# A change to a kernel

A Trainium2 kernel in Tile. Each change is traced through the code before it is run; then its result is given, and at the end why.

## The kernel

This version passes the check below. Lines that stand in the diff are not repeated here, as marked.

~~~python
from contextlib import ExitStack
import concourse.bass as bass
import concourse.tile as tile
# ... lines 4 to 9 stand in the diff
AF = mybir.ActivationFunctionType
ALU = mybir.AluOpType
AX = mybir.AxisListType
PSUM = bass.MemoryType.PSUM
DRAM = bass.MemoryType.DRAM
P = 128
# ... lines 16 to 22 stand in the diff
def kernel_body(
    ctx: ExitStack,
    tc: tile.TileContext,
    x: bass.AP,
    adjT: bass.AP,
    w0: bass.AP, w0T: bass.AP, a0: bass.AP,
    wnT: bass.AP, bn: bass.AP, wlT: bass.AP, bl: bass.AP,
    w2: bass.AP, w2T: bass.AP, a2: bass.AP,
    w3: bass.AP, w3T: bass.AP, a3: bass.AP,
    out: bass.AP,
):
    nc = tc.nc
    N, F = x.shape
    NT = (N + P - 1) // P
    NP = NT * P
    LAST = N - (NT - 1) * P
    FC = F // P
# ... lines 40 to 47 stand in the diff
    ident = const.tile([P, P], F32, name="ident")
    nc.gpsimd.memset(ident, 0.0)
    nc.gpsimd.affine_select(out=ident, in_=ident, compare_op=ALU.not_equal, fill=1.0, base=0,
                            pattern=[[-1, P]], channel_multiplier=1)
    upto = const.tile([P, P], BF, name="upto")
    nc.gpsimd.memset(upto, 1.0)
    nc.gpsimd.affine_select(out=upto, in_=upto, compare_op=ALU.is_ge, fill=0.0, base=0,
                            pattern=[[1, P]], channel_multiplier=-1)
    below = const.tile([P, P], BF, name="below")
    nc.gpsimd.memset(below, 1.0)
    nc.gpsimd.affine_select(out=below, in_=below, compare_op=ALU.is_gt, fill=0.0, base=0,
                            pattern=[[1, P]], channel_multiplier=-1)
    onecol = const.tile([P, 2 * P - 1], BF, name="onecol")
    nc.gpsimd.memset(onecol, 0.0)
    nc.gpsimd.memset(onecol[:, P - 1:P], 1.0)
# ... lines 63 to 78 stand in the diff
        return t0, nt, t0 * P, nt * P
    def load_nodes(dst, src, t0, nt, eng=None):
        eng = eng or nc.sync
        full = nt
        if src.shape[0] == N and t0 + nt == NT and LAST < P:
            full = nt - 1
            nc.gpsimd.memset(dst[:, full, :], 0.0)
            r0 = (NT - 1) * P
            for a, z in _row_pieces(LAST):
                eng.dma_start(out=dst[a:z, full, :], in_=src[r0 + a:r0 + z, :])
        if full:
            eng.dma_start(out=dst[:, :full, :],
                          in_=src[t0 * P:(t0 + full) * P, :].rearrange("(t p) f -> p t f", p=P))
    def store_nodes(dst, src, t0, nt):
        full = nt
        if dst.shape[0] == N and t0 + nt == NT and LAST < P:
            full = nt - 1
            r0 = (NT - 1) * P
            for a, z in _row_pieces(LAST):
                nc.sync.dma_start(out=dst[r0 + a:r0 + z, :], in_=src[a:z, full, :])
        if full:
            nc.sync.dma_start(out=dst[t0 * P:(t0 + full) * P, :].rearrange("(t p) f -> p t f", p=P),
                              in_=src[:, :full, :])
    def load_w(pool, src, name):
        t = pool.tile([P, FC, src.shape[1]], F32, name=name)
# ... lines 104 to 112 stand in the diff
        nc.scalar.activation(rs[:, :nt], mv[:, :nt, 1], AF.Sqrt, bias=eps)
        nc.vector.reciprocal(rs[:, :nt], rs[:, :nt])
        for s in range(nt):
            nc.vector.tensor_scalar(y[:, s, :], y[:, s, :], mv[:, s, 0:1], rs[:, s:s + 1],
                                    op0=ALU.subtract, op1=ALU.mult)
        store_nodes(dst, y, t0, nt)
# ... lines 119 to 144 stand in the diff
            wsb = load_w(wp, w, "wsb")
            wTsb = load_w(wp, wT, "wTsb")
            asb = load_w(wp, a, "asb")
            wa = wp.tile([P, FC, 2 * H], F32, name="wa")
            pa = ps.tile([P, FC, 2 * H], F32, name="pf")
            for c in range(FC):
                for k in range(FC):
# ... lines 152 to 158 stand in the diff
                load_nodes(xb, xin, t0, nt)
                for s in range(nt):
                    t = t0 + s
                    pt = ps.tile([P, FC, P], F32, name="pt")
                    for c in range(FC):
# ... lines 164 to 328 stand in the diff
                        nc.scalar.activation(e, e, AF.Exp)
                        nc.vector.scalar_tensor_tensor(y[:, s, :], y[:, s, :], 0.0, e,
                                                       op0=ALU.max, op1=ALU.add)
                        nc.vector.scalar_tensor_tensor(y[:, s, :], y[:, s, :], -1.0, xr[:, 0, :],
                                                       op0=ALU.add, op1=ALU.add)
# ... lines 334 to 363 stand in the diff
            nc.scalar.dma_start(out=bnb, in_=bn.to_broadcast([P, F]))
            blb = wp.tile([P, F], F32, name="blb")
            nc.scalar.dma_start(out=blb, in_=bl.to_broadcast([P, F]))
            for b in range(NB):
                t0, nt, i0, w_ = block(b)
                pct = ps.tile([P, BW], F32, name="pct", tag="pm")
                for t in range(NT):
# ... lines 371 to 377 stand in the diff
                                     start=True, stop=True)
                cnt = sp.tile([P, 3, BT], F32, name="cnt")
# ... lines 380 to 413 stand in the diff
                    for c in range(FC):
                        nc.tensor.matmul(pi, xT[:, c, :], wl[:, c, :], start=c == 0, stop=c == FC - 1)
                    xi = sp.tile([P, F], F32, name="xi")
                    nc.vector.tensor_tensor(xi, pi, blb, op=ALU.add)
                    nc.vector.scalar_tensor_tensor(xi, xi, 0.01, xi, op0=ALU.mult, op1=ALU.max)
                    pj = ps.tile([P, F], F32, name="pj", tag="pm")
                    for c in range(FC):
                        nc.tensor.matmul(pj, nb[:, c, s * P:(s + 1) * P], wn[:, c, :],
                                         start=c == 0, stop=c == FC - 1)
                    y = sp.tile([P, 1, F], F32, name="y")
                    xj = y[:, 0, :]
                    nc.vector.scalar_tensor_tensor(xj, pj, cnt[:, 1, s:s + 1], bnb,
                                                   op0=ALU.mult, op1=ALU.add)
# ... lines 427 to 433 stand in the diff
    sage(xs[0], xs[1])
    attention(2, xs[1], w2, w2T, a2, 8, 64, True, xs[2])
    attention(3, xs[2], w3, w3T, a3, 4, 128, True, out)
def _layout(inputs):
    import numpy as np
    def flat(v):
        return np.ascontiguousarray(v)
    def placed(a1, a2, heads, dim):
        m = np.zeros((heads * dim, 2 * heads), a1[0].dtype)
        for h in range(heads):
            m[h * dim:(h + 1) * dim, h] = a1[h]
            m[h * dim:(h + 1) * dim, heads + h] = a2[h]
        return m
    i = {k: np.asarray(v) for k, v in inputs.items()}
    d = {"x": flat(i["x"]), "adjT": flat(i["adj"].T)}
    w = i["L0_gnn_W"].transpose(1, 0, 2).reshape(512, 512)
    a = i["L0_gnn_a"]
    d["w0"], d["w0T"], d["a0"] = flat(w), flat(w.T), placed(a[:, :64], a[:, 64:], 8, 64)
    d["wnT"], d["bn"] = flat(i["L1_gnn_W_nb"].T), flat(i["L1_gnn_b_nb"]).reshape(1, 512)
    d["wlT"], d["bl"] = flat(i["L1_gnn_W_line"].T), flat(i["L1_gnn_b_line"]).reshape(1, 512)
    w, a = i["L2_gnn_W"], i["L2_gnn_a"][0]
    d["w2"], d["w2T"], d["a2"] = flat(w), flat(w.T), placed(a[:, :64], a[:, 64:], 8, 64)
    w, a = i["L3_gnn_W"], i["L3_gnn_a"][:, 0]
    d["w3"], d["w3T"], d["a3"] = flat(w), flat(w.T), placed([a[:128]] * 4, [a[128:]] * 4, 4, 128)
    return d
def kernel(**inputs):
    import concourse.bacc as _bacc
    from concourse.bass_utils import run_bass_kernel_spmd as _run
    nc = _bacc.Bacc("TRN2", target_bir_lowering=False, num_devices=1)
    arrays, args = {}, []
    for name, a in _layout(inputs).items():
        arrays[f"in_{name}_dram"] = a
        args.append(nc.dram_tensor(f"in_{name}_dram", a.shape, mybir.dt.from_np(a.dtype),
                                   kind="ExternalInput").ap())
    n, f = arrays["in_x_dram"].shape
    args.append(nc.dram_tensor("out_0_dram", (n, f), F32, kind="ExternalOutput").ap())
    with tile.TileContext(nc) as tc:
        kernel_body(tc, *args)
    r = _run(nc, [arrays], core_ids=[0])
    return r.results[0]["out_0_dram"]
~~~

## The check

Each version is built for the chip and then run in the instruction-level simulator with its race detector on. The run must end, and the outputs must be finite and agree with the reference within bounds. A version can fail by a data race, a semaphore race, a deadlock, NaN or inf, wrong values, a read of memory that it has not written, or a refusal by the build. The simulator fills memory that was never written with NaN and refuses most reads of bytes that still belong to an earlier tile. Tile gives a tile its slot at its first write; tiles of one tag take their slots in the order in which the code first writes them, while other ready work may be reordered; a deadlock over slots is found when the kernel is built.

## Change 1, to the kernel above

~~~diff
--- before.py
+++ after.py
@@ -4,6 +4,7 @@
 from concourse import mybir
 from concourse._compat import with_exitstack
 F32 = mybir.dt.float32
+F32R = mybir.dt.float32r
 BF = mybir.dt.bfloat16
 F8 = mybir.dt.float8e4
 I32 = mybir.dt.int32
@@ -16,7 +17,8 @@
 LN_EPS = 1e-5
 ALPHA = 0.2
 NEIGHBOURS = 64.0
-BIG = 1e30
+RCLAMP = 82.0
+STEP = float(2 ** 40)
 def _row_pieces(n):
     return [(0, n)] if n % 16 == 0 else [(0, n // 16 * 16), (n // 16 * 16, n)]
 @with_exitstack
@@ -40,8 +42,16 @@
     BT = 4
     BW = BT * P
     NB = (NT + BT - 1) // BT
-    WHW = 520
-    assert F == 512 and NT % 2 == 0 and NT <= P
+    NIB = 4
+    base, extra = divmod(NT, NIB)
+    IBS, t_ = [], 0
+    for b_ in range(NIB):
+        n_ = base + (b_ < extra)
+        IBS.append((t_, n_))
+        t_ += n_
+    IT = IBS[0][1]
+    IW = IT * P
+    assert F == 512 and NT <= P and IT <= 8
     const = ctx.enter_context(tc.tile_pool(name="const", bufs=1))
     dram = ctx.enter_context(tc.tile_pool(name="dram", bufs=1, space=DRAM))
     xs = [dram.tile([NP, F], F32, name=f"x{i}") for i in range(3)]
@@ -63,16 +73,23 @@
     onesb = const.tile([P, 1], BF, name="onesb")
     nc.gpsimd.memset(onesb, 0.0)
     nc.gpsimd.memset(onesb[:NT, :], 1.0)
-    thr = const.tile([P, 1], F32, name="thr")
-    nc.gpsimd.iota(thr, pattern=[[0, 1]], base=0, channel_multiplier=1,
-                   allow_small_or_imprecise_dtypes=True)
-    nc.vector.tensor_scalar(thr, thr, -0.5, NEIGHBOURS - 0.5, op0=ALU.mult, op1=ALU.add)
     eps = const.tile([P, 1], F32, name="eps")
     nc.gpsimd.memset(eps, LN_EPS)
-    rows = const.tile([P, NP], F32, name="rows")
-    nc.gpsimd.memset(rows, 0.0)
+    c1 = const.tile([P, 2, 4], F32, name="c1")
+    c1w = const.tile([P, 2, 2], F32, name="c1w")
+    c2 = const.tile([P, 2, 16], F32, name="c2")
+    iv = ident.rearrange("p (k c) -> p k c", c=32)
+    nc.vector.tensor_reduce(c1[:, 0, :], iv[:, :, 0:3], AX.X, ALU.add)
+    nc.vector.tensor_reduce(c1[:, 1, :], iv[:, :, 3:6], AX.X, ALU.add)
+    nc.vector.tensor_scalar(c1[:, 0, :], c1[:, 0, :], 2.0, None, op0=ALU.mult)
+    nc.vector.tensor_scalar(c1[:, 1, :], c1[:, 1, :], -2.0, None, op0=ALU.mult)
+    nc.vector.tensor_tensor(c1w, c1[:, :, 0:2], c1[:, :, 2:4], op=ALU.add)
+    iv = ident.rearrange("p (k c) -> p k c", c=8)
+    nc.vector.tensor_reduce(c2[:, 0, :], iv[:, :, 0:3], AX.X, ALU.add)
+    nc.vector.tensor_reduce(c2[:, 1, :], iv[:, :, 3:6], AX.X, ALU.add)
+    nc.vector.tensor_scalar(c2[:, 0, :], c2[:, 0, :], -1.0, None, op0=ALU.mult)
+    nc.vector.tensor_scalar(c2[:, 1, :], c2[:, 1, :], 2.0, None, op0=ALU.mult)
     mask = const.tile([P, NT, NP], F8, name="mask")
-    big = ctx.enter_context(tc.tile_pool(name="big", bufs=1))
     def block(b):
         t0 = b * BT
         nt = min(BT, NT - t0)
@@ -104,9 +121,9 @@
         nc.scalar.dma_start(out=t, in_=src.rearrange("(c p) m -> p c m", p=P))
         return t
     def layernorm_store(pool, y, t0, nt, dst):
-        st = pool.tile([P, BT, 6], F32, name="st")
-        mv = pool.tile([P, BT, 2], F32, name="mv")
-        rs = pool.tile([P, BT], F32, name="rs")
+        st = pool.tile([P, IT, 6], F32, name="st")
+        mv = pool.tile([P, IT, 2], F32, name="mv")
+        rs = pool.tile([P, IT], F32, name="rs")
         for s in range(nt):
             nc.vector.bn_stats(out=st[:, s, :], in_=y[:, s, :])
             nc.vector.bn_aggr(out=mv[:, s, :], in_=st[:, s, :])
@@ -119,26 +136,29 @@
     def build_mask():
         with tc.tile_pool(name="adj", bufs=2) as ap:
             if LAST < P:
-                nc.gpsimd.memset(mask[:, NT - 1, :], -0.5)
+                nc.gpsimd.memset(mask[:, NT - 1, :], 0.0)
             if N < NP:
-                nc.gpsimd.memset(mask[:, :, N:NP], -0.5)
+                nc.gpsimd.memset(mask[:, :, N:NP], 0.0)
             for t in range(NT):
                 n = P if t < NT - 1 else LAST
                 raw = ap.tile([P, N], I32, name="raw")
                 for a, z in _row_pieces(n):
                     nc.sync.dma_start(out=raw[a:z, :], in_=adjT[t * P + a:t * P + z, :])
-                nc.vector.tensor_scalar(mask[:n, t, :N], raw[:n, :], 0.0, 0.5, op0=ALU.is_gt,
-                                        op1=ALU.subtract, saturate=False)
+                nc.vector.tensor_scalar(mask[:n, t, :N], raw[:n, :], 0.0, None, op0=ALU.is_gt,
+                                        saturate=False)
     def attention(li, xin, w, wT, a, H, D, elu, dst):
-        D1 = D + 1
-        wide = D == P
-        ncol = H * D1
-        assert ncol <= WHW and D * H == F
-        wh = big.tile([P, NT, WHW], F32, name="wh", tag="big")
-        whv = wh[:, :, :ncol].rearrange("p t (h e) -> p t h e", h=H)
-        fc = colp.tile([P, NT, 2 * H], F32, name="fc")
-        nf2 = colp.tile([P, NT, H], F32, name="nf2")
-        cs = colp.tile([P, WHW], F32, name="cs")
+        HG = H // 2
+        HS = P // D
+        R8 = 8 * H
+        vd = dram.tile([NP, F], F32, name=f"v{li}")
+        rd = dram.tile([H, NP], F32, name=f"r{li}")
+        sden = colp.tile([P, NT, 88], BF, name="sden")
+        qc = colp.tile([P, NT, H], F32, name="qc")
+        rc = colp.tile([P, NT, H], F32, name="rc")
+        sc = colp.tile([P, NT, H], F32, name="sc")
+        bi = colp.tile([P, NT, H], F32, name="bi")
+        te = colp.tile([P, NT, 2, H], F32, name="te")
+        meanb = colp.tile([P, F], F32, name="meanb")
         with tc.tile_pool(name="pro_w", bufs=1) as wp, \
                 tc.tile_pool(name="pro", bufs=2) as pp, \
                 tc.tile_pool(name="pro_ps", bufs=2, space=PSUM) as ps:
@@ -152,7 +172,10 @@
                     nc.tensor.matmul(pa[:, c, :], wTsb[:, k, c * P:(c + 1) * P], asb[:, k, :],
                                      start=k == 0, stop=k == FC - 1)
             nc.vector.tensor_copy(wa, pa)
-            nc.gpsimd.memset(whv[:, :, :, D:D1], 1.0)
+            nc.gpsimd.memset(sden, 0.0)
+            fc = wp.tile([P, NT, 2 * H], F32, name="fc")
+            dc = wp.tile([P, NT, H], F32, name="dc")
+            xsum = wp.tile([P, FC, NT], F32, name="xsum")
             for b in range(NB):
                 t0, nt, _, _ = block(b)
                 xb = pp.tile([P, BT, F], F32, name="xb")
@@ -164,165 +187,173 @@
                         nc.tensor.transpose(pt[:, c, :], xb[:, s, c * P:(c + 1) * P], ident)
                     xT = pp.tile([P, FC, P], F32, name="xT")
                     nc.scalar.copy(xT, pt)
+                    n = P if t < NT - 1 else LAST
+                    nc.vector.tensor_reduce(xsum[:, :, t], xT[:, :, :n], AX.X, ALU.add)
+                    pf = ps.tile([P, 2 * H], F32, name="pf")
+                    for c in range(FC):
+                        nc.tensor.matmul(pf, xT[:, c, :], wa[:, c, :],
+                                         start=c == 0, stop=c == FC - 1)
                     pw = ps.tile([P, H, D], F32, name="pw")
-                    pf = ps.tile([P, 2 * H], F32, name="pf")
                     for c in range(FC):
                         nc.tensor.matmul(pw.rearrange("p h d -> p (h d)"), xT[:, c, :], wsb[:, c, :],
                                          start=c == 0, stop=c == FC - 1)
-                    for c in range(FC):
-                        nc.tensor.matmul(pf, xT[:, c, :], wa[:, c, :],
-                                         start=c == 0, stop=c == FC - 1)
-                    nc.vector.tensor_copy(whv[:, t, :, :D], pw)
                     nc.scalar.copy(fc[:, t, :], pf)
-        f1 = fc[:, :, :H]
-        f2 = fc[:, :, H:]
-        nc.vector.tensor_scalar(nf2, f2, ALPHA - 1.0, None, op0=ALU.mult)
-        if li == 0:
-            build_mask()
-        with tc.tile_pool(name="gm", bufs=1) as gp, \
-                tc.tile_pool(name="gacc", bufs=2) as ga, \
-                tc.tile_pool(name="gps", bufs=2, space=PSUM) as ps:
-            lo = gp.tile([P, H], F32, name="lo")
-            nc.vector.tensor_reduce(lo, f2.rearrange("p t h -> p h t"), AX.X, ALU.min)
-            pl = ps.tile([P, P], F32, name="pl", tag="pg")
-            nc.tensor.transpose(pl[:H, :], lo, ident)
-            lo1 = gp.tile([P, 1], F32, name="lo1")
-            nc.vector.memset(lo1, 0.0)
-            nc.vector.tensor_reduce(lo1[:H, :], pl[:H, :], AX.X, ALU.min)
-            pb = ps.tile([P, H], F32, name="pb", tag="pg")
-            nc.tensor.matmul(pb, lo1.to_broadcast([P, P]), ident[:, :H], start=True, stop=True)
-            lom = gp.tile([P, 1, H], F32, name="lom")
-            nc.vector.tensor_scalar(lom[:, 0, :], pb, -1.0, None, op0=ALU.add)
-            up = gp.tile([P, NT, H], F32, name="up")
-            nc.vector.tensor_tensor(up, f2, lom.to_broadcast([P, NT, H]), op=ALU.subtract)
-            nc.vector.tensor_scalar(up, up, 2.0, None, op0=ALU.mult)
-            sel = gp.tile([P, 2, P], F32, name="sel")
-            nc.gpsimd.memset(sel, 0.0)
-            nc.gpsimd.memset(sel[:, 0, 2 * H:2 * H + 1], 1.0)
-            nc.gpsimd.memset(sel[:LAST, 1, 2 * H:2 * H + 1], 1.0)
-            half = (ncol + 1) // 2
-            for c0, c1 in ((0, half), (half, ncol)):
-                pc = ps.tile([P, 512], F32, name="pc", tag="pg")
-                for t in range(NT):
-                    nc.tensor.matmul(pc[:, :c1 - c0], sel[:, int(t == NT - 1), :], wh[:, t, c0:c1],
-                                     start=t == 0, stop=t == NT - 1)
-                nc.scalar.copy(cs[:, c0:c1], pc[:, :c1 - c0])
-            g = gp.tile([P, NT, H], F32, name="g")
-            for h in range(H):
-                acc = ga.tile([P, NP], F32, name="acc")
-                for t in range(NT):
-                    u = up[:, t, h:h + 1]
-                    if t == 0:
-                        nc.vector.tensor_scalar(acc, mask[:, t, :], u, None, op0=ALU.mult)
-                    else:
-                        nc.vector.scalar_tensor_tensor(acc, mask[:, t, :], u, acc,
-                                                       op0=ALU.mult, op1=ALU.max)
-                for b in range(NB):
-                    t0, nt, i0, _ = block(b)
-                    pg = ps.tile([P, BT, P], F32, name="pg", tag="pg")
-                    for s in range(nt):
-                        nc.tensor.transpose(pg[:, s, :], acc[:, i0 + s * P:i0 + (s + 1) * P], ident)
-                    nc.vector.tensor_reduce(g[:, t0:t0 + nt, h], pg[:, :nt, :], AX.X, ALU.max)
-            K = 2 * H + 1
-            cr = gp.tile([P, NT, K], F32, name="cr")
-            nc.vector.tensor_scalar(cr[:, :, 2 * H], g[:, :, 0], 0.0, None, op0=ALU.is_le)
-            nc.vector.tensor_tensor(g, g, lom.to_broadcast([P, NT, H]), op=ALU.add)
-            nc.vector.tensor_scalar(cr[:, :, :H], f1, 1.0 - ALPHA, None, op0=ALU.mult)
-            v = cr[:, :, H:2 * H]
-            nc.vector.tensor_tensor(v, f1, g, op=ALU.add)
-            nc.vector.tensor_scalar(v, v, ALPHA - 1.0, 0.0, op0=ALU.mult, op1=ALU.min)
-            nc.vector.scalar_tensor_tensor(v, g, -ALPHA, v, op0=ALU.mult, op1=ALU.add)
+                    nc.scalar.activation(dc[:, t, :], fc[:, t, H:], AF.Exp, scale=ALPHA)
+                    vt = pp.tile([P, H, D], F32, name="vt")
+                    nc.vector.tensor_tensor(vt, pw, dc[:, t, :].rearrange("p (h e) -> p h e", e=1)
+                                            .to_broadcast([P, H, D]), op=ALU.mult)
+                    nc.sync.dma_start(out=vd[t * P:(t + 1) * P, :],
+                                      in_=vt.rearrange("p h d -> p (h d)"))
+            if li == 0:
+                build_mask()
+            f1 = fc[:, :, :H]
+            f2 = fc[:, :, H:]
+            nc.vector.tensor_scalar(rc, f1, RCLAMP, -RCLAMP, op0=ALU.min, op1=ALU.max)
+            nc.scalar.activation(rc, rc, AF.Exp, scale=ALPHA - 1.0)
             for b in range(NB):
                 t0, nt, i0, w_ = block(b)
-                pr = ps.tile([P, BW], F32, name="pr", tag="pg")
-                for s in range(nt):
-                    nc.tensor.transpose(pr[:K, s * P:(s + 1) * P], cr[:, t0 + s, :], ident)
-                nc.scalar.copy(rows[:K, i0:i0 + w_], pr[:K, :w_])
+                pr = ps.tile([P, BW], F32, name="pr", tag="pt")
+                for s in range(nt):
+                    nc.tensor.transpose(pr[:H, s * P:(s + 1) * P], rc[:, t0 + s, :], ident)
+                rr = pp.tile([H, BW], F32, name="rr")
+                nc.scalar.copy(rr[:, :w_], pr[:H, :w_])
+                nc.sync.dma_start(out=rd[:, i0:i0 + w_], in_=rr[:, :w_])
+            nc.scalar.activation(qc, f2, AF.Exp, scale=1.0 - ALPHA)
+            nc.vector.tensor_scalar(sc.bitcast(I32), qc.bitcast(I32), 0x7F800000, None,
+                                    op0=ALU.bitwise_and)
+            nc.vector.reciprocal(sc, sc)
+            nc.vector.tensor_scalar(sc, sc, STEP, None, op0=ALU.mult)
+            nc.vector.scalar_tensor_tensor(bi, qc, -1.0, sc, op0=ALU.mult, op1=ALU.mult)
+            pieces = sden[:, :, :R8].rearrange("p t (h c) -> p t h c", c=8)
+            rest = wp.tile([P, NT, H], F32, name="rest")
+            for c0 in (0, 3):
+                if c0:
+                    nc.vector.tensor_tensor(dc, dc, qc, op=ALU.mult)
+                nc.vector.tensor_copy(pieces[:, :, :, c0], dc)
+                nc.vector.tensor_tensor(rest, dc, pieces[:, :, :, c0], op=ALU.subtract)
+                nc.vector.tensor_copy(pieces[:, :, :, c0 + 1], rest)
+                nc.vector.tensor_tensor(rest, rest, pieces[:, :, :, c0 + 1], op=ALU.subtract)
+                nc.vector.tensor_copy(pieces[:, :, :, c0 + 2], rest)
+            xm = wp.tile([P, FC], F32, name="xm")
+            nc.vector.tensor_reduce(xm, xsum, AX.X, ALU.add)
+            pm = ps.tile([P, F], F32, name="pm", tag="pw")
+            for c in range(FC):
+                nc.tensor.matmul(pm, xm[:, c:c + 1].to_broadcast([P, P]), wsb[:, c, :],
+                                 start=c == 0, stop=c == FC - 1)
+            nc.scalar.mul(meanb, pm, 1.0 / N)
+            for b in range(NB):
+                t0, nt, i0, w_ = block(b)
+                ptd = ps.tile([P, BW], F32, name="ptd", tag="pw")
+                for t in range(NT):
+                    nc.tensor.matmul(ptd[:R8, :w_], sden[:, t, :R8], mask[:, t, i0:i0 + w_],
+                                     start=t == 0, stop=t == NT - 1)
+                tsb = pp.tile([P, BW], F32, name="tsb")
+                nc.scalar.copy(tsb[:R8, :w_], ptd[:R8, :w_])
+                pte = ps.tile([P, BT, 2, H], F32, name="pte", tag="pf")
+                for s in range(nt):
+                    nc.tensor.matmul(pte[:, s, :, :], tsb[:R8, s * P:(s + 1) * P], c2[:R8, :, :H],
+                                     start=True, stop=True)
+                nc.vector.tensor_copy(te[:, t0:t0 + nt, :, :], pte[:, :nt, :, :])
         with tc.tile_pool(name="at_t", bufs=6) as tp, \
-                tc.tile_pool(name="at_b", bufs=2) as bp, \
+                tc.tile_pool(name="at_y", bufs=3) as yp, \
+                tc.tile_pool(name="at_v", bufs=4) as vp, \
+                tc.tile_pool(name="at_r", bufs=6) as rp, \
                 tc.tile_pool(name="at_h", bufs=1) as hp, \
                 tc.tile_pool(name="at_s", bufs=2) as sp, \
-                tc.tile_pool(name="at_po", bufs=2, space=PSUM) as pop, \
-                tc.tile_pool(name="at_pb", bufs=2, space=PSUM) as pbp:
-            units = [(b, h) for b in range(NB) for h in range(H)]
-            nbank = 2 if wide else 1
-            per = BT // nbank
-            bc, po, hb = {}, {}, {}
-            def broadcast(k):
-                b, h = units[k]
-                _, _, i0, w_ = block(b)
-                both = []
-                for r, name in ((h, "fb"), (H + h, "vb")):
-                    pbt = pbp.tile([P, BW], F32, name="pbt")
-                    nc.tensor.matmul(pbt[:, :w_], ident[:, r:r + 1].to_broadcast([P, P]),
-                                     rows[:, i0:i0 + w_], start=True, stop=True)
-                    sb = bp.tile([P, BW], F32, name=name)
-                    nc.scalar.copy(sb[:, :w_], pbt[:, :w_])
-                    both.append(sb)
-                bc[k] = both
-            def exponent(k, pr):
-                b, h = units[k]
-                _, _, _, w_ = block(b)
-                fb, vb = bc[k]
-                t = tp.tile([P, 2, BW], F32, name="t")
-                for q in range(2):
-                    j = 2 * pr + q
-                    nc.vector.scalar_tensor_tensor(t[:, q, :w_], fb[:, :w_], nf2[:, j, h:h + 1], vb[:, :w_],
-                                                   op0=ALU.max, op1=ALU.add)
-                return t
-            def exponential(k, pr, t):
-                b, h = units[k]
-                _, _, i0, w_ = block(b)
-                nc.vector.scalar_tensor_tensor(t[:, :, :w_], mask[:, 2 * pr:2 * pr + 2, i0:i0 + w_], BIG,
-                                               t[:, :, :w_], op0=ALU.mult, op1=ALU.min)
-                for q in range(2):
-                    j = 2 * pr + q
-                    nc.scalar.activation(t[:, q, :w_], t[:, q, :w_], AF.Exp, bias=f2[:, j, h:h + 1])
-            def product(k, pr, t):
-                b, h = units[k]
-                _, nt, i0, w_ = block(b)
-                if pr == 0:
-                    po[k] = pop.tile([P, nbank, 512], F32, name="po")
-                o = po[k]
-                for q in range(2):
-                    j = 2 * pr + q
-                    for s in range(nt):
-                        n, m = divmod(s, per)
-                        nc.tensor.matmul(o[:, n, m * D1:(m + 1) * D1], t[:, q, s * P:(s + 1) * P],
-                                         whv[:, j, h, :], start=(j == 0 and m == 0), stop=False,
-                                         skip_group_check=True)
-                if pr == NT // 2 - 1:
-                    for s in range(nt):
-                        n, m = divmod(s, per)
-                        nc.tensor.matmul(o[:, n, m * D1:(m + 1) * D1],
-                                         rows[:, i0 + s * P:i0 + (s + 1) * P],
-                                         cs[:, h * D1:(h + 1) * D1], start=False, stop=True,
-                                         skip_group_check=True)
-                    normalise(k)
-            def normalise(k):
-                b, h = units[k]
-                _, nt, _, _ = block(b)
-                o = po.pop(k)
-                if h == 0:
-                    hb[b] = hp.tile([P, BT, F], F32, name="hb")
-                rec = sp.tile([P, BT, 1], F32, name="rec")
-                for n in range(nbank):
-                    m = min(per, nt - n * per)
-                    if m <= 0:
+                tc.tile_pool(name="at_po", bufs=1, space=PSUM) as pop, \
+                tc.tile_pool(name="at_pd", bufs=1, space=PSUM) as pdp, \
+                tc.tile_pool(name="at_ps", bufs=2, space=PSUM) as ps:
+            def unit(ib, g, hb, nbt):
+                t0, nt = IBS[ib]
+                i0, wi = t0 * P, nt * P
+                half = (nt + 1) // 2 * P
+                cuts = ((0, half), (half, wi))
+                heads = list(range(g * HG, (g + 1) * HG))
+                rb = []
+                for h in heads:
+                    r_ = rp.tile([P, IW], F32, name="rb")
+                    nc.gpsimd.dma_start(out=r_[:, :wi], in_=rd[h:h + 1, i0:i0 + wi].to_broadcast([P, wi]))
+                    rb.append(r_)
+                po = pop.tile([P, 2, 2, 512], F32, name="po")
+                pd = pdp.tile([P, 2, 512], F32, name="pd")
+                seen = set()
+                def den(j, y):
+                    for c, (a_, z) in enumerate(cuts):
+                        for k, h in enumerate(heads):
+                            kk = k if HG == 4 else k + 2 * (j % 2)
+                            nc.tensor.matmul(pd[32 * kk:32 * kk + 32, c, :z - a_],
+                                             sden[:, j, 8 * h:8 * h + 32], y[:, k, a_:z],
+                                             start=(kk, c) not in seen, stop=j >= NT - (2 if HG == 2 else 1))
+                            seen.add((kk, c))
+                late = []
+                for j in range(NT):
+                    vj = vp.tile([P, 256], F32, name="vj")
+                    nc.sync.dma_start(out=vj, in_=vd[j * P:(j + 1) * P, g * 256:(g + 1) * 256])
+                    ts = []
+                    y = yp.tile([P, HG, IW], BF, name="y")
+                    for k, h in enumerate(heads):
+                        t = tp.tile([P, IW], F32, name="t")
+                        nc.vector.scalar_tensor_tensor(t[:, :wi], rb[k][:, :wi], qc[:, j, h:h + 1],
+                                                       mask[:, j, i0:i0 + wi], op0=ALU.max, op1=ALU.mult)
+                        nc.scalar.activation(y[:, k, :wi], t[:, :wi], AF.Sigmoid,
+                                             bias=bi[:, j, h:h + 1], scale=sc[:, j, h:h + 1])
+                        ts.append(t)
+                    for s in range(2):
+                        for c, (a_, z) in enumerate(cuts):
+                            for m in range(HS):
+                                k = s * HS + m
+                                nc.tensor.matmul(po[m * D:(m + 1) * D, s, c, :z - a_],
+                                                 vj[:, k * D:(k + 1) * D], ts[k][:, a_:z],
+                                                 start=j == 0, stop=j == NT - 1)
+                    late.append((j, y))
+                    if j % 2:
                         continue
-                    ov = o[:, n, :m * D1].rearrange("p (m e) -> p m e", m=m)
-                    s0 = n * per
-                    nc.vector.reciprocal(rec[:, s0:s0 + m, :], ov[:, :, D:D1])
-                    nc.vector.tensor_tensor(hb[b][:, s0:s0 + m, h * D:(h + 1) * D], ov[:, :, :D],
-                                            rec[:, s0:s0 + m, :].to_broadcast([P, m, D]), op=ALU.mult)
-                if h == H - 1:
-                    finish(b)
-            def finish(b):
-                t0, nt, _, _ = block(b)
-                y = hb.pop(b)
+                    while len(late) > 1:
+                        den(*late.pop(0))
+                while late:
+                    den(*late.pop(0))
+                ob = sp.tile([P, 2, IW], F32, name="ob", bufs=1)
+                db = sp.tile([P, IW], F32, name="db", bufs=1)
+                for c, (a_, z) in enumerate(cuts):
+                    nc.vector.tensor_copy(ob[:, 0, a_:z], po[:, 0, c, :z - a_])
+                    nc.scalar.copy(ob[:, 1, a_:z], po[:, 1, c, :z - a_])
+                for c, (a_, z) in enumerate(cuts):
+                    nc.scalar.copy(db[:, a_:z], pd[:, c, :z - a_])
+                pe = ps.tile([P, IT, 2, HG], F32, name="pe", tag="pq")
+                cc = c1 if HG == 4 else c1w
+                for s in range(nt):
+                    nc.tensor.matmul(pe[:, s, :, :], db[:, s * P:(s + 1) * P], cc, start=True, stop=True)
+                e = sp.tile([P, IT, 2, HG], F32, name="e2")
+                nc.vector.tensor_tensor(e[:, :nt], pe[:, :nt], te[:, t0:t0 + nt, :, g * HG:(g + 1) * HG],
+                                        op=ALU.add)
+                rec = sp.tile([P, IT, HG], F32, name="rec")
+                nc.vector.tensor_tensor(rec[:, :nt], e[:, :nt, 0, :], rc[:, t0:t0 + nt, g * HG:(g + 1) * HG],
+                                        op=ALU.mult)
+                nc.vector.tensor_tensor(rec[:, :nt], rec[:, :nt], e[:, :nt, 1, :], op=ALU.add)
+                if g == 0:
+                    nc.vector.tensor_scalar(nbt[:, :nt, :], rec[:, :nt, 0:1], 0.0, None, op0=ALU.is_equal)
+                nc.vector.tensor_tensor(rec[:, :nt], rec[:, :nt], nbt[:, :nt, :].to_broadcast([P, nt, HG]),
+                                        op=ALU.add)
+                nc.vector.reciprocal(rec[:, :nt], rec[:, :nt])
+                for s0 in range(0, nt, 2):
+                    m = min(2, nt - s0)
+                    pt = ps.tile([P, 2, HG, D], F32, name="pt", tag="pq")
+                    ptv = pt.rearrange("p m h d -> p m (h d)")
+                    for s in range(m):
+                        for k in range(2):
+                            nc.tensor.transpose(ptv[:, s, k * P:(k + 1) * P],
+                                                ob[:, k, (s0 + s) * P:(s0 + s + 1) * P], ident)
+                    nc.vector.tensor_tensor(
+                        hb[:, s0:s0 + m, g * 256:(g + 1) * 256].rearrange("p m (h d) -> p m h d", h=HG),
+                        pt[:, :m], rec[:, s0:s0 + m, :].rearrange("p m (h e) -> p m h e", e=1)
+                        .to_broadcast([P, m, HG, D]), op=ALU.mult)
+            def finish(ib, y, nbt):
+                t0, nt = IBS[ib]
                 for s in range(nt):
                     xr = sp.tile([P, 1, F], F32, name="xr")
                     load_nodes(xr, xin, t0 + s, 1, nc.gpsimd)
+                    nc.vector.scalar_tensor_tensor(y[:, s, :], meanb, nbt[:, s, :], y[:, s, :],
+                                                   op0=ALU.mult, op1=ALU.add)
                     if elu:
                         e = sp.tile([P, F], F32, name="e")
                         nc.vector.tensor_scalar(e, y[:, s, :], 0.0, None, op0=ALU.min)
@@ -334,30 +365,29 @@
                     else:
                         nc.vector.tensor_tensor(y[:, s, :], y[:, s, :], xr[:, 0, :], op=ALU.add)
                 layernorm_store(sp, y, t0, nt, dst)
-            steps = [(k, pr) for k in range(len(units)) for pr in range(NT // 2)]
-            held = {}
-            broadcast(0)
-            for n in range(len(steps) + 4):
-                if n < len(steps):
-                    k, pr = steps[n]
-                    if pr == NT // 4 and k + 1 < len(units):
-                        broadcast(k + 1)
-                    held[n] = exponent(k, pr)
-                if 0 <= n - 1 < len(steps):
-                    exponential(*steps[n - 1], held[n - 1])
-                if 0 <= n - 4:
-                    product(*steps[n - 4], held.pop(n - 4))
+            for ib in range(NIB):
+                hb = hp.tile([P, IT, F], F32, name="hb")
+                nbt = sp.tile([P, IT, 1], F32, name="nbt")
+                for g in range(2):
+                    unit(ib, g, hb, nbt)
+                finish(ib, hb, nbt)
     def sage(xin, dst):
-        xa = big.tile([P, NT, F], F32, name="xa", tag="big")
+        xld = dram.tile([NP, F], F32R, name="xl")
         with tc.tile_pool(name="sg_w", bufs=1) as wp, \
                 tc.tile_pool(name="sg", bufs=2) as sp, \
                 tc.tile_pool(name="sg_k", bufs=3) as kp, \
+                tc.tile_pool(name="sg_l", bufs=4) as lp, \
                 tc.tile_pool(name="sg_n", bufs=1) as np_, \
                 tc.tile_pool(name="sg_ps", bufs=2, space=PSUM) as ps, \
                 tc.tile_pool(name="sg_pn", bufs=1, space=PSUM) as pn:
-            for b in range(NB):
-                t0, nt, _, _ = block(b)
-                load_nodes(xa[:, t0:t0 + nt, :], xin, t0, nt)
+            xh = wp.tile([P, NT, F], F32R, name="xh")
+            for t in range(NT):
+                xt = lp.tile([P, 1, F], F32, name="xt")
+                load_nodes(xt, xin, t, 1)
+                nc.vector.tensor_copy(xh[:, t, :], xt[:, 0, :])
+                xl = lp.tile([P, F], F32R, name="xl0")
+                nc.vector.tensor_tensor(xl, xt[:, 0, :], xh[:, t, :].bitcast(F32), op=ALU.subtract)
+                nc.sync.dma_start(out=xld[t * P:(t + 1) * P, :], in_=xl)
             wn = load_w(wp, wnT, "wn")
             wl = load_w(wp, wlT, "wl")
             bnb = wp.tile([P, F], F32, name="bnb")
@@ -371,7 +401,7 @@
                     nc.tensor.matmul(pct[:, :w_], onecol[:, P - 1 - t:2 * P - 1 - t],
                                      mask[:, t, i0:i0 + w_], start=t == 0, stop=t == NT - 1)
                 ct = sp.tile([P, BW], BF, name="ct")
-                nc.vector.tensor_scalar(ct[:, :w_], pct[:, :w_], P / 2.0, None, op0=ALU.add)
+                nc.vector.tensor_copy(ct[:, :w_], pct[:, :w_])
                 pcn = ps.tile([P, BT], F32, name="pcn", tag="pm")
                 for s in range(nt):
                     nc.tensor.matmul(pcn[:, s:s + 1], ct[:, s * P:(s + 1) * P], onesb,
@@ -380,34 +410,42 @@
                 nc.vector.tensor_scalar(cnt[:, 0, :nt], pcn[:, :nt], NEIGHBOURS, 1.0,
                                         op0=ALU.min, op1=ALU.max)
                 nc.vector.reciprocal(cnt[:, 1, :nt], cnt[:, 0, :nt])
-                nc.vector.tensor_scalar(cnt[:, 2, :nt], pcn[:, :nt], 0.0, None, op0=ALU.is_gt)
+                nc.vector.tensor_scalar(cnt[:, 2, :nt], pcn[:, :nt], 0.0, None, op0=ALU.is_gt,
+                                        saturate=False)
                 pnb = [pn.tile([P, BW], F32, name=f"pnb{c}") for c in range(FC)]
                 def kept(t):
                     pk = ps.tile([P, BW], F32, name="pk")
                     nc.tensor.matmul(pk[:, :w_], upto, mask[:, t, i0:i0 + w_], start=True, stop=False)
                     nc.tensor.matmul(pk[:, :w_], below[:, t:t + 1].to_broadcast([P, P]), ct[:, :w_],
                                      start=False, stop=True)
-                    kt = kp.tile([P, BW], F32, name="kt")
-                    nc.vector.scalar_tensor_tensor(kt[:, :w_], pk[:, :w_], thr, mask[:, t, i0:i0 + w_],
+                    kt = kp.tile([P, BW], F32R, name="kt")
+                    nc.vector.scalar_tensor_tensor(kt[:, :w_], pk[:, :w_], NEIGHBOURS, mask[:, t, i0:i0 + w_],
                                                    op0=ALU.is_le, op1=ALU.mult)
-                    nc.scalar.activation(kt[:, :w_], kt[:, :w_], AF.Relu, scale=2.0)
                     return kt
+                def low(t):
+                    xl = lp.tile([P, F], F32R, name="xl1")
+                    nc.sync.dma_start(out=xl, in_=xld[t * P:(t + 1) * P, :])
+                    return xl
                 ahead = [kept(0), kept(1)]
                 for t in range(NT):
                     kt = ahead.pop(0)
+                    xl = low(t)
                     if t + 2 < NT:
                         ahead.append(kept(t + 2))
                     for c in range(FC):
-                        nc.tensor.matmul(pnb[c][:, :w_], xa[:, t, c * P:(c + 1) * P], kt[:, :w_],
-                                         start=t == 0, stop=t == NT - 1)
+                        nc.tensor.matmul(pnb[c][:, :w_], xh[:, t, c * P:(c + 1) * P], kt[:, :w_],
+                                         start=t == 0, stop=False)
+                        nc.tensor.matmul(pnb[c][:, :w_], xl[:, c * P:(c + 1) * P], kt[:, :w_],
+                                         start=False, stop=t == NT - 1)
                 nb = np_.tile([P, FC, BW], F32, name="nb")
                 for c in range(FC):
                     nc.scalar.copy(nb[:, c, :w_], pnb[c][:, :w_])
                 for s in range(nt):
-                    xt = xa[:, t0 + s, :]
+                    xt = lp.tile([P, 1, F], F32, name="xt")
+                    load_nodes(xt, xin, t0 + s, 1)
                     pt = ps.tile([P, FC, P], F32, name="pt", tag="pm")
                     for c in range(FC):
-                        nc.tensor.transpose(pt[:, c, :], xt[:, c * P:(c + 1) * P], ident)
+                        nc.tensor.transpose(pt[:, c, :], xt[:, 0, c * P:(c + 1) * P], ident)
                     xT = sp.tile([P, FC, P], F32, name="xT")
                     nc.scalar.copy(xT, pt)
                     pi = ps.tile([P, F], F32, name="pi", tag="pm")
@@ -427,7 +465,7 @@
                     nc.vector.scalar_tensor_tensor(xj, xj, 0.01, xj, op0=ALU.mult, op1=ALU.max)
                     nc.vector.scalar_tensor_tensor(xj, xj, cnt[:, 2, s:s + 1], xi,
                                                    op0=ALU.mult, op1=ALU.add)
-                    nc.vector.tensor_tensor(xj, xj, xt, op=ALU.add)
+                    nc.vector.tensor_tensor(xj, xj, xt[:, 0, :], op=ALU.add)
                     layernorm_store(sp, y, t0 + s, 1, dst)
     colp = ctx.enter_context(tc.tile_pool(name="cols", bufs=1))
     attention(0, x, w0, w0T, a0, 8, 64, False, xs[0])
~~~

### Trace

1. The hunks, in order.
- Header: adds `F32R`, `RCLAMP`, `STEP`; drops `BIG`.
- Blocks: `IBS`, `IT`, `IW`, with `NIB = 4`.
- Constants: `thr`, `rows` and the pool `big` go; `c1`, `c1w`, `c2` are built from `ident`.
- `layernorm_store`: `st`, `mv`, `rs` are sized by `IT`.
- `build_mask`: the mask becomes 0/1, with pads 0.
- Attention prologue: DRAM `vd`, `rd`; SBUF `sden`, `qc`, `rc`, `sc`, `bi`, `te`, `meanb`; PSUM tags `pf`, `pt`, `pw`.
- Attention main: `unit`, `den`, `finish`; PSUM `po`, `pd`, tag `pq`.
- `sage`: `xh`, `xl`, `kt` and the DRAM tile `xld` are `F32R`; two new `nc.sync` DMAs touch `xld`; `ct` and `kept` follow the 0/1 mask.

The value of `N` is not printed, so no SBUF total can be formed. NT = 22 serves only as an example: `IBS` = (0,6), (6,6), (12,5), (17,5), `IW` = 768.

2. Removed code. All waits are generated by Tile, so no written wait leaves with it. The removed loop `for c0, c1 in ...` would have shadowed the new constant `c1` inside `attention`; with it gone, `cc = c1 if HG == 4 else c1w` sees the tile.

3. PSUM banks. Prologue: `pf` (64 fp32 at most, `pte` included), `pt` and `pw` (512 fp32 each), two buffers each, 6 banks. Main: `po` [2,2,512] is 4 banks, `pd` is 2, and `pq` is 2 × 1, since `pt` is 2·HG·D = 512 fp32. The total is exactly 8. The cuts are at most 512 wide because `IT <= 8`; for nt = 5 they are (0,384) and (384,640).

4. Accumulation groups. With D = 64, `po[m*D:(m+1)*D, s, c]` opens two groups per bank, on partitions 0–63 and 64–127. The Trainium skill, "PSUM — Partial Sum Buffer", states that a starting matmul clears the bits only on the quadrants it writes, so these groups are independent. In `den` with HG = 4, kk = 0..3 starts at j = 0. With HG = 2, j = 0 starts kk 0 and 1, j = 1 starts kk 2 and 3, and j = 20, 21 stop them. All 128 partitions of `pd` are written before `db` copies them. The vector copy reads `po` banks 0–1 and the scalar copy reads banks 2–3, which are disjoint.

5. Slots. Does `y` (3 buffers) lock up?
- j = 0: `late` = [0].
- j = 1: [0,1], then `continue`.
- j = 2: the third tile is written, and `den` runs for 0 and 1.
- j = 3: [2,3]. j = 4: [2,3,4], then two are drained.
- j = 21: [20,21], drained by `while late`.

The peak is 3. `t` holds 4 of 6 per j. `rb` holds 4 of 6; the next unit's last two loads wait for readers in the previous unit, and those need nothing later from the gpsimd queue. `kt` has one popped and two ahead, 3 of 3. No cycle forms.

6. First writes. `sden` is cleared by `nc.gpsimd.memset(sden, 0.0)`, and its widest read is 8·7 + 32 = 88 columns, its full width. `xsum`, `fc`, `dc` and `vd` are written for every t. `rd` and `te` are written for every block. `nbt[:, :nt]` is written at g = 0 before its first read. `hb[:, :nt]` gets columns 0–255 at g = 0 and 256–511 at g = 1. `build_mask()` runs in layer 0 before the `ptd` matmuls read `mask`. No unwritten byte is read.

7. Attention values. exp(leaky(f1+f2)) = e^f1 · d · max(r, q), with d = e^(0.2·f2), q = e^(0.8·f2) and r = e^(−0.8·f1); e^f1 cancels in the softmax. `sc` is a power of two, so `sc·t + bi` is exactly 0 at t = q and y = 0.5. At t = r > q the argument is at least 2^17 and y = 1. A masked entry gives about −2^40 and y = 0.
- `c1` weights rows 32k+0..2 by 2 and rows 32k+3..5 by −2.
- `c2` weights rows 8k+0..2 by −1 and rows 8k+3..5 by 2.
- So e0 = 2Σd·y − Σd, the sum of d where r > q.
- And e1 = 2Σdq − 2Σdq·y, the sum of dq where q ≥ r.

`rec` = r·e0 + e1 is the denominator. A node without neighbours, pad nodes included, gives 0, so `nbt` = 1, the reciprocal is 1 and `meanb` is added. The algebra holds and stays finite for moderate f2.

8. Sage values. `pct` is now the plain count per tile, at most 128, which bf16 holds exactly. `pk` is the inclusive prefix count, and `is_le NEIGHBOURS` times `mask` keeps the first 64. `pnb[c]` starts at t = 0 on the `xh` matmul and stops at t = NT−1 on the `xl` matmul. `xh + xl` rebuilds x, so the sum matches the old one.

9. DMA operands, by queue and dtype.
- `vd` store and `vj` load: F32 to F32 on sync, plain copies.
- `rd` store: F32 to F32 on sync.
- `rb`: a broadcast source on gpsimd, F32 to F32.
- `xld = dram.tile([NP, F], F32R, name="xl")`, written by `nc.sync.dma_start(out=xld[t * P:(t + 1) * P, :], in_=xl)`, with `xl` an `F32R` tile.
- `low`: `xl = lp.tile([P, F], F32R, name="xl1")`, then `nc.sync.dma_start(out=xl, in_=xld[...])`.

Are the last two plain copies, given that both sides carry the same dtype name? The Trainium skill, "DMA: Bandwidth & Descriptors", states that a float32r source is read as float32, so a float32r destination always counts as a cast. It further states that a cast during DMA is limited to the GpSimd software path, and that this is enforced at build time. Both DMAs have an `F32R` destination, neither applies `.bitcast(F32)`, and both are issued from `nc.sync`, the hardware path. The first is met at t = 0 of the load loop in `sage`. This is an operand that the queue does not allow, whatever the schedule.

10. Remaining operands. `pd[96:128]` is a column tile at 96; the Trainium skill, "TensorE: Matmul & The Clock Gate", lists 0/32/64/96 as valid tile positions matching the output's start partition, though it also notes a fault on quadrant 3 of one bus. A refusal there would fall in the same class. GpSimd touches no PSUM tile. Each new vector instruction has at most one PSUM input.

11. Weighing. Banks, slots, first writes and algebra close in steps 3 to 8. The casting DMA of step 9 is certain and is met while the kernel is built, before any simulation, so it ranks above the unknown SBUF total and any numerical effect of the steep sigmoid. The forecast is a refusal by the build at the sync DMA into `xld`.

Verdict before the run: the build refuses it (chance of passing: 14 in 100).

### Result

The version was refused by the build.

~~~text
ValueError: only gpsimd can initiate dmas that cast (dtypes that differ, or float32r to float32r), but attempted to cast in_=AP(tensor=Tile(name='xl0_8322', shape=VecI64([128, 512]), dtype=dt.float32r, base_partition=0, manual_sbuf_range=None, manual_base_name=None, donated_from=None), offset=0, ap=[[512, 128], [1, 512]], const_val=None, runtime_checks=(), dep_tracking_offset=None) to out=AP(tensor=Tile(name='xl_8296', shape=VecI64([3328, 512]), dtype=dt.float32r, base_partition=0, manual_sbuf_range=None, manual_base_name=None, donated_from=None), offset=0, ap=[[512, 128], [1, 512]], const_val=None, runtime_checks=(), dep_tracking_offset=None)
  line 509, in kernel: kernel_body(tc, *args)
  line 472, in kernel_body: sage(xs[0], xs[1])
  line 390, in sage: nc.sync.dma_start(out=xld[t * P:(t + 1) * P, :], in_=xl)
~~~

## Trying a fix

Step 9 found it: `in_` is `xl0` [128, 512] and `out` is `xld` [3328, 512], float32r to float32r on sync; `low` repeats the slip. Both move to gpsimd. The 3328 also gives NT = 26, overfilling SBUF, so pool `lp` shrinks.

~~~diff
--- before.py
+++ after.py
@@ -377,5 +377,5 @@
                 tc.tile_pool(name="sg", bufs=2) as sp, \
                 tc.tile_pool(name="sg_k", bufs=3) as kp, \
-                tc.tile_pool(name="sg_l", bufs=4) as lp, \
+                tc.tile_pool(name="sg_l", bufs=2) as lp, \
                 tc.tile_pool(name="sg_n", bufs=1) as np_, \
                 tc.tile_pool(name="sg_ps", bufs=2, space=PSUM) as ps, \
@@ -386,7 +386,7 @@
                 load_nodes(xt, xin, t, 1)
                 nc.vector.tensor_copy(xh[:, t, :], xt[:, 0, :])
-                xl = lp.tile([P, F], F32R, name="xl0")
+                xl = lp.tile([P, F], F32R, name="xl0", tag="xl")
                 nc.vector.tensor_tensor(xl, xt[:, 0, :], xh[:, t, :].bitcast(F32), op=ALU.subtract)
-                nc.sync.dma_start(out=xld[t * P:(t + 1) * P, :], in_=xl)
+                nc.gpsimd.dma_start(out=xld[t * P:(t + 1) * P, :], in_=xl)
             wn = load_w(wp, wnT, "wn")
             wl = load_w(wp, wlT, "wl")
@@ -424,6 +424,6 @@
                     return kt
                 def low(t):
-                    xl = lp.tile([P, F], F32R, name="xl1")
-                    nc.sync.dma_start(out=xl, in_=xld[t * P:(t + 1) * P, :])
+                    xl = lp.tile([P, F], F32R, name="xl1", tag="xl")
+                    nc.gpsimd.dma_start(out=xl, in_=xld[t * P:(t + 1) * P, :])
                     return xl
                 ahead = [kept(0), kept(1)]
~~~

GpSimd may issue casting copies, and `F32R` stays the producers' dtype. In `sage` the pools sum to about 227,600 bytes per partition, above about 208 KiB. Two buffers and one shared `xl` tag save 16,384, leaving about 211,200. At most one `xl` and one `xt` are live at once, so two slots cannot lock. The remaining risk is that thin margin and float32r or sigmoid behaviour not yet simulated. Chance of passing: 72 in 100.

The patched version passed the check.

The pass confirms that both copies are legal on gpsimd; it was not run on a chip. The message names only the store into `xld`, where the build stopped; that the load in `low` would be refused on sync follows from the same rule. The patch cures the fault and keeps every `F32R` tile. It gives up the sync queue for these copies and buffer depth in `lp`. That SBUF was overfilled is a sum no run tested, so the `lp` and tag hunks are not proven necessary. Another place to mend is viewing both sides as `F32` on sync.

## Why change 1 failed

The deciding rule stands in the message and in the Trainium skill, "DMA: Bandwidth & Descriptors": a float32r destination always makes the DMA a cast, even from a float32r source, and only GpSimd may issue a cast. The refusal comes at build time. Before the change no tile was `F32R`, so every sync copy in `sage` was plain.

On a chip. The build refuses this version, so no program exists and nothing reaches a chip.

The trace in hindsight. Step 9 decided it, with the right rule, both DMAs and the point where the build stops.

Steps 1, 3, 4 and 5 took numbers from the example NT = 22 because `N` is not printed. The refusal gives NP = 3328, so NT = 26, `IBS` = (0,7), (7,7), (14,6), (20,6) and `IW` = 896. The widest cut is then 512, still one bank. No block has nt = 5, as in step 3; the last two j, which stop the `pd` groups in step 4 with HG = 2 and are drained at the end in step 5, are 24 and 25.

The patched version leaves `den` unchanged and passed, so the check accepts the `pd[96:128]` output that step 10 doubted. The forms of the values in steps 7 and 8 also held within the bounds. By the sum, the larger `lp` pool of the failing version would not have fitted in SBUF: not run.

To carry over. When a change gives tiles the dtype float32r, list every DMA whose destination is such a tile and read its queue. On sync or scalar it is refused as a cast even when both sides are float32r, unless both sides are viewed as `F32`. Issuing it from gpsimd makes it legal.
